# A change to a kernel

A Trainium2 kernel in raw Bass. Each change is traced through the code before it is run; then its result is given, and at the end why.

## The inputs

The reference program's inputs, by name, type and shape:

~~~text
x: float32 [4, 512, 512]
fside_BxS2xS2_0: float32 [4, 512, 512]
ctx_1024: float32 [4, 512, 256]
L0_ffn_gate_w: float32 [8, 512]
L0_ffn_w1: float32 [8, 512, 2048]
L0_ffn_b1: float32 [8, 2048]
L0_ffn_w2: float32 [8, 2048, 512]
L0_ffn_b2: float32 [8, 512]
~~~

## The kernel

This version passes the check below. Parts that the changes do not touch are left out, as marked.

~~~python
from contextlib import ExitStack
import concourse.bass as bass
from concourse import mybir
ALU = mybir.AluOpType
ACT = mybir.ActivationFunctionType
F32 = mybir.dt.float32
F32R = mybir.dt.float32r
BF16 = mybir.dt.bfloat16
U32 = mybir.dt.uint32
AX = mybir.AxisListType
ds = bass.ds
P = 128
# ... lines 13 to 28 left out
):
    B, T, D = x.shape
    O = gate_up.shape[1]
    I = ctx_w.shape[2]
    E, _, DFF = w1.shape
    TOPK = 2
    TT = T // P
    KD = D // P
    KI = I // P
# ... lines 38 to 53 stand in the diff
            return stack.enter_context(nc.sbuf_tensor(name, shape, dt))
        def sem(name):
            return ctx.enter_context(nc.semaphore(name))
        def each(name):
            return [sem(f"{name}{b}") for b in range(B)]
        slot = [ctx.enter_context(nc.psum_tensor(f"slot{i}", [P, 2, 512], F32)) for i in range(4)]
# ... lines 60 to 70 stand in the diff
        SLOTS = [uses.split() for uses in SLOT_USES]
        ALL_DRAINED = [len(uses) for uses in SLOTS]
        def place(use):
            for i, uses in enumerate(SLOTS):
# ... lines 75 to 82 stand in the diff
        neg_half = sb("neg_half", [P, 4])
        half = sb("half", [P, 4])
        euler = sb("euler", [P, TOPK * NT])
        gwt_hi = sb("gwt_hi", [P, KD, E], F32R)
        gwt_lo = sb("gwt_lo", [P, KD, E], F32R)
# ... lines 88 to 95 left out
        lk = sb("lk", [P, TOPK, NT])
        lmax = sb("lmax", [P, NT])
        lsub = sb("lsub", [P, TOPK, NT])
        lexp = sb("lexp", [P, TOPK, NT])
# ... lines 100 to 116 stand in the diff
        var_e = [batch_sb(f"var_e{c}_", [P, TT]) for c in (1, 2)]
        rstd = [batch_sb(f"rstd{c}_", [P, TT]) for c in (1, 2)]
        nmean = [batch_sb(f"nmean{c}_", [P, TT]) for c in (1, 2)]
        nmr = [batch_sb(f"nmr{c}_", [P, TT]) for c in (1, 2)]
        peak = [batch_sb("peak_x", [P, 2, KD]), batch_sb("peak_a", [P, 2, KI])]
        clip = batch_sb("clip", [P, 2, KD])
        crec = batch_sb("crec", [P, KD])
        ratio = batch_sb("ratio", [P, KD])
        sroot = batch_sb("sroot", [P, KD])
        smooth = batch_sb("smooth", [P, 2, KD])
# ... lines 127 to 149 stand in the diff
        filled = [sem(f"filled{i}") for i in range(4)]
        drained = [sem(f"drained{i}") for i in range(4)]
        dve_link = sem("dve_link")
        pool_link = sem("pool_link")
        gwt_ps, gwt_ready = sem("gwt_ps"), sem("gwt_ready")
        var_ready, rstd_ready, nmr_ready = each("var_ready"), each("rstd_ready"), each("nmr_ready")
        xn_ready, xn2_ready = each("xn_ready"), each("xn2_ready")
        ratio_ready, root_ready, smooth_ready = each("ratio_ready"), each("root_ready"), each("smooth_ready")
        srow_ready, wmul_ready = each("srow_ready"), each("wmul_ready")
# ... lines 159 to 178 stand in the diff
            sp.dma_start(gw_rows, gate_w).then_inc(gw_load, 16)
            def load_x(b):
                sp.dma_start(res[:, b * TT:(b + 1) * TT, :], x_v[b]).then_inc(x_load[b], 16)
            def load_w(b):
                sp.dma_start(wv[b][:, :, :], wt_v[b]).then_inc(w_load[b], 16)
# ... lines 184 to 191 left out
            for b in range(B):
                sp.dma_start(cv[b][:, :, :], cx_v[b]).then_inc(c_load[b], 16)
            sp.wait_ge(top_ready, 1)
# ... lines 195 to 228 stand in the diff
            for j in range(TT):
                sp.wait_ge(y_free, before + (B - 1) * TT + j + 1)
                sp.dma_start(out_v[B - 1, :, j, :], res[:, (B - 1) * TT + j, :]).then_inc(stored, 16)
            sp.wait_ge(stored, 16 * (B - 1 + TT))
        @block.gpsimd
        def _(pool):
            g = nc.gpsimd
            g.memset(ident[:, :], 0.0).then_inc(pool_link, 1)
# ... lines 237 to 321 left out
            add_residual(2, 1)
            add_residual(3, 0)
# ... lines 324 to 332 stand in the diff
            pe.wait_ge(consts_ready, 1)
            pe.wait_ge(gw_load, 16)
            for k in range(KD):
                last = t.transpose(bank[7][:, k * E:(k + 1) * E], gw_rows[:, k * P:(k + 1) * P], ident[0:E, 0:E])
            last.then_inc(gwt_ps, 1)
            pe.wait_ge(gwt_ready, 1)
            def fill(use):
                i, n = place(use)
                if n:
                    pe.wait_ge(drained[i], n)
                return slot[i], filled[i]
            def emptied(use):
                i, n = place(use)
                pe.wait_ge(drained[i], n + 1)
            def raw_weight(b, h):
                pe.wait_ge(w_load[b], 16)
                ps, full = fill(f"w.{b}.{h}")
                for k in range(H):
                    for j in range(OT):
                        at = (H * h + k) * P
                        last = t.transpose(ps[:, k, j * P:(j + 1) * P], wv[b][:, j, at:at + P], ident[:, :])
                last.then_inc(full, 1)
            def raw_context(b):
# ... lines 356 to 360 left out
                last.then_inc(full, 1)
# ... lines 362 to 387 left out
            def rounded_w(b, c, h):
# ... lines 389 to 395 left out
                last.then_inc(full, 1)
            def scale_row(b, c):
# ... lines 398 to 401 left out
                last.then_inc(full, 1)
            def product(b, c, h):
# ... lines 404 to 408 left out
                for j in range(H):
                    at = (H * h + j) * P
                    for k in range(n):
                        last = t.matmul(ps[:, j, :], xq[b][:, k, at:at + P], wq[b][:, k, :],
                                        start=(k == 0), stop=(k == n - 1))
                last.then_inc(full, 1)
            def gated(b):
                ps, full = fill(f"a.{b}")
                for j in range(TT):
                    pe.wait_ge(a_ready[b], j + 1)
                    for k in range(KI):
                        last = t.transpose(ps[:, k, j * P:(j + 1) * P], xv[b][:, j, k * P:(k + 1) * P], ident[:, :])
                last.then_inc(full, 1)
            def normed2(b, h):
                ps, full = fill(f"y.{b}.{h}")
                for j in range(TT):
                    pe.wait_ge(xn2_ready[b], j + 1)
                    for k in range(H):
                        at = (H * h + k) * P
# ... lines 428 to 442 stand in the diff
                ps, full = fill("e")
                t.matmul(ps[:, 0, 0:E], logit_sum[:, 0:1].to_broadcast([E, P]), ident[0:E, 0:E],
                         start=True, stop=True).then_inc(full, 1)
            def logit_columns():
                for i in range(4):
                    pe.wait_ge(drained[i], ALL_DRAINED[i])
                for n in range(NT):
                    last = t.transpose(bank[3][:, n * E:(n + 1) * E],
                                       wsc_row[n // TT][0:E, n % TT * P:(n % TT + 1) * P], ident[0:E, 0:E])
                last.then_inc(logcol_ps, 1)
# ... lines 453 to 541 left out
            normed2(3, 1)
            router(2)
# ... lines 544 to 595 stand in the diff
            def normalise(b, c):
                act.wait_ge(nmr_ready[b], c)
                for j in range(TT):
                    s.activation(xv[b][:, j, :], res[:, b * TT + j, :], ACT.Identity, bias=nmr[c - 1][b][:, j:j + 1],
                                 scale=rstd[c - 1][b][:, j:j + 1]).then_inc(xn_ready[b] if c == 1 else xn2_ready[b], 1)
            sums = [0]
            def summed(ins):
                sums[0] += 1
                ins.then_inc(mom_link, 1)
                act.wait_ge(mom_link, sums[0])
            def moments(b, c):
                act.wait_ge(x_load[b], 16)
                for j in range(TT):
                    ins = s.activation(xv[b][:, j, :], res[:, b * TT + j, :], ACT.Identity,
# ... lines 610 to 612 left out
                for j in range(TT):
                    ins = s.activation(xv[b][:, j, :], res[:, b * TT + j, :], ACT.Square,
                                       bias=nmean[0][b][:, j:j + 1], accum_out=mv[b][:, j, 1:2])
# ... lines 616 to 618 left out
            def drain(use):
                i, n = place(use)
                act.wait_ge(filled[i], n + 1)
                return slot[i], drained[i]
            def keep_smooth_row(b, c):
                n = D if c == 1 else I
                ps, _ = drain(f"r{c}.{b}")
                s.copy(rows[b][:, 0:n], ps[:, 1, 0:n]).then_inc(srow_ready[b], 1)
            def round_x(b, c):
                n = D if c == 1 else I
                act.wait_ge(xscale_ready[b], c)
                for j in range(TT):
                    v = xv[b][:, j, 0:n]
                    s.activation(v, v, ACT.Copy, bias=ROUND, scale=rscale[b][:, 0, j:j + 1]).then_inc(xr_ready[b], 1)
            def integers_x(b, c, h):
                act.wait_ge(wmul_ready[b], OT * c)
                ps, empty = drain(f"xq{c}.{b}.{h}" if c == 1 else f"xq2.{b}")
                s.activation(xq[b][:, H * h:H * h + H, :], ps[:, :, :], ACT.Copy, bias=-ROUND).then_inc(empty, 1)
            def integers_w(b, c, h):
                ps, empty = drain(f"wq{c}.{b}.{h}" if c == 1 else f"wq2.{b}")
                s.activation(wq[b][:, H * h:H * h + H, :], ps[:, :, :], ACT.Copy, bias=-ROUND).then_inc(empty, 1)
            def keep_scale_row(b, c):
                ps, empty = drain(f"s{c}.{b}")
                s.copy(wsc_row[b][:, :], ps[:, 0, :]).then_inc(empty, 1)
            def gate(b, h):
                i, n = place(f"p1.{b}.{h}")
# ... lines 645 to 662 stand in the diff
            moments(1, 1)
            normalise(0, 1)
# ... lines 665 to 713 left out
            integers_x(1, 2, 0)
            gate(3, 1)
# ... lines 716 to 723 stand in the diff
            keep_scale_row(2, 2)
            keep_logits(0)
            round_x(3, 2)
            keep_scale_row(3, 2)
# ... lines 728 to 772 stand in the diff
            chain = [0]
            def link(ins):
                chain[0] += 1
                ins.then_inc(dve_link, 1)
                dve.wait_ge(dve_link, chain[0])
# ... lines 778 to 780 left out
            v.tensor_tensor(gwt_lo[:, :, :], g_ps, gwt_hi[:, :, :].bitcast(F32), ALU.subtract).then_inc(gwt_ready, 1)
            def drain(use):
                i, n = place(use)
                dve.wait_ge(filled[i], n + 1)
                return slot[i], drained[i]
            def emptied(use):
                i, n = place(use)
                dve.wait_ge(drained[i], n + 1)
            def moments(b, c):
# ... lines 790 to 800 left out
                v.tensor_scalar(var_e[c - 1][b][:, :], mv[b][:, :, 1], LN_EPS, None, ALU.add).then_inc(var_ready[b], 1)
# ... lines 802 to 837 left out
            def smooth_x(b, c):
                n = D if c == 1 else I
                dve.wait_ge(srow_ready[b], c)
                ps, empty = drain(f"r{c}.{b}")
                row = ps[:, 0:1, 0:n].to_broadcast([P, TT, n])
                m = xv[b][:, :, 0:n]
                v.tensor_tensor(m, m, row, ALU.mult).then_inc(empty, 1)
# ... lines 845 to 849 left out
            def dequant(b, c, h):
                emptied(f"s{c}.{b}")
                ps, empty = drain(f"p{c}.{b}.{h}")
                dst = xv[b] if c == 1 else wv[b]
                for j in range(H):
                    ins = v.scalar_tensor_tensor(out=dst[:, H * h + j, :], in0=ps[:, j, :],
                                                 scalar=scale[b][:, 0, H * h + j:H * h + j + 1], in1=wsc_row[b][:, :],
# ... lines 857 to 867 stand in the diff
                v.tensor_reduce(logit_sum[:, :], logit_part[:, :], AX.X, ALU.add).then_inc(sum_ready, 1)
                ps, empty = drain("e")
                v.tensor_copy(sum_row[:, :], ps[:, 0, 0:E]).then_inc(empty, 1)
# ... lines 871 to 873 left out
            def pick_logits():
# ... lines 875 to 880 left out
                for k in range(TOPK):
                    link(v.tensor_tensor(picked[:, :, :], cols,
                                         onehot[:, k:k + 1, :].to_broadcast([P, NT, E]), ALU.mult))
                    link(v.tensor_reduce(lk[:, k, :], picked[:, :, :], AX.X, ALU.add))
# ... lines 885 to 897 stand in the diff
            amax_w(1, 0)
# ... lines 899 to 972 left out
            keep_lo(2, 1)
# ... lines 974 to 1030 stand in the diff
def kernel(**inputs):
    import numpy as np
# ... lines 1033 to 1036 left out
    for name in _INS:
        a = np.ascontiguousarray(inputs[name])
        arrays[f"in_{name}"] = a
        args.append(nc.dram_tensor(f"in_{name}", a.shape, mybir.dt.from_np(a.dtype), kind="ExternalInput").ap())
    args.append(nc.dram_tensor("out_x", _OUT, F32, kind="ExternalOutput").ap())
# ... lines 1042 to 1044 left out
~~~

## The check

Each version is built for the chip and then run in the instruction-level simulator with its race detector on. The run must end, and the outputs must be finite and agree with the reference within bounds. A version can fail by a data race, a semaphore race, a deadlock, NaN or inf, wrong values, a read of memory that it has not written, or a refusal by the build. The simulator fills memory that was never written with NaN and refuses most reads of bytes that still belong to an earlier tile. The race detector takes semaphore waits and drains, with what follows from them, as order. Queue order serves between TensorE's matmuls and transposes, except in the row-tile case below; on another engine it does not order a compute instruction's write after an earlier compute instruction's read, whatever the distance. It also counts as data races, when nothing orders them, two engines on one PSUM bank and 32-partition quadrant, reads included; two matmuls from different row tiles of one tiling mode into one bank and quadrant; and two Pool instructions in which different Q7 cores both read or both write the same 16 partitions, the cores being counted from each operand's start partition. A wait on an engine's compute instruction covers its earlier compute instructions. Most reads of SBUF or PSUM bytes last written under another tensor's name are refused, padding included.

## Change 1, to the kernel above

~~~diff
--- before.py
+++ after.py
@@ -38,16 +38,17 @@
     OT = O // P
     H = KD // 2
     NT = B * TT
-    FT = 4
-    GROUPS = DFF // (FT * P)
-    PAIRS = TOPK * GROUPS // 2
+    FW = 2 * P
+    EP = DFF // FW
+    PAIRS = TOPK * EP
+    NU = PAIRS * 2
     assert O == 2 * I and T == 512 and D == 512 and OT == TT == KD == 4
     x_v = x.rearrange("b (p j) d -> b p j d", j=TT)
     out_v = out.rearrange("b (p j) d -> b p j d", j=TT)
     wt_v = gate_up.rearrange("b (j p) d -> b p j d", p=P)
     cx_v = ctx_w.rearrange("b (j p) i -> b p j i", p=P)
-    w1_v = w1.rearrange("e (k p) (u f) -> e u p k f", p=P, f=P)
-    w2_v = w2.rearrange("e (u f) d -> e u f d", f=P)
+    w1_v = w1.rearrange("e (k p) (u f) -> e u p k f", p=P, f=FW)
+    w2_v = w2.rearrange("e (u r f) d -> e u f r d", r=2, f=P)
     b1_v = b1.rearrange("e (u f) -> e u f", f=P)
     with ExitStack() as ctx:
         def sb(name, shape, dt=F32, stack=ctx):
@@ -60,11 +61,11 @@
         bank = [slot[i // 2][:, i % 2, :] for i in range(8)]
         SLOT_USES = (
             ("w.3.0 c.1 x.2.1 p1.0.1 wq1.1.0 x.3.1 a.0 r1.3 p1.2.1 s1.3 wq1.3.0 xq1.3.1 p1.3.0 wq2.1 c.3 a.3 xq2.2 "
-             "r2.3 s2.3 wq2.3 p2.3.0 y.1.1 y.2.1 r.2 "),
+             "r2.3 s2.3 wq2.3 p2.3.0 y.1.1 y.2.1 r.2 e "),
             ("w.2.0 w.3.1 x.2.0 xq1.0.0 wq1.0.0 x.3.0 wq1.1.1 xq1.2.0 xq1.2.1 wq1.2.1 c.2 wq1.3.1 xq2.1 p2.1.0 "
-             "y.0.0 wq2.2 r.0 p2.2.1 p2.3.1 y.1.0 y.2.0 "),
+             "y.0.0 wq2.2 r.0 p2.2.1 p2.3.1 y.1.0 y.2.0 r.3 "),
             ("w.0.1 w.1.0 x.0.1 x.1.1 w.2.1 s1.0 r1.1 xq1.1.0 xq1.1.1 s1.1 p1.1.0 wq1.2.0 s1.2 p1.2.0 xq2.0 s2.0 "
-             "p2.0.0 a.2 s2.1 p2.1.1 xq2.3 r.1 y.3.1 r.3 e "),
+             "p2.0.0 a.2 s2.1 p2.1.1 xq2.3 r.1 y.3.1 "),
             ("w.0.0 w.1.1 x.0.0 x.1.0 r1.0 c.0 xq1.0.1 wq1.0.1 p1.0.0 r1.2 p1.1.1 r2.0 xq1.3.0 a.1 wq2.0 r2.1 "
              "p2.0.1 p1.3.1 r2.2 y.0.1 s2.2 p2.2.0 y.3.0 "),
         )
@@ -75,8 +76,11 @@
                 if use in uses:
                     return i, uses.index(use)
         res = sb("res", [P, NT, D])
-        xt_hi = sb("xt_hi", [P, KD, B * T], F32R)
-        xt_lo = sb("xt_lo", [P, KD, B * T], F32R)
+        N_OP = 14
+        B11H, B11L, B21H, B21L, B22H, B22L, T1H, T1L, T3H, T3L, T2H, T2L, T4L, T4H = range(N_OP)
+        HI_AT = ((B11H, B21H), (T1L, B22H))
+        LO_AT = ((B11L, B21L), (T3L, B22L))
+        FULL_AT = ((T2H, T4H), (T1H, T3H))
         ident = sb("ident", [P, P])
         ones = sb("ones", [P, P])
         iota8 = sb("iota8", [P, E])
@@ -100,17 +104,18 @@
         lden = sb("lden", [P, NT])
         lrec = sb("lrec", [P, NT])
         rw = sb("rw", [P, PAIRS, NT])
-        b1_rows = sb("b1_rows", [TOPK * GROUPS * FT, P])
+        b1_rows = sb("b1_rows", [NU, P])
         gelu_warm = sb("gelu_warm", [P, 1])
-        b1_col = sb("b1_col", [P, TOPK * GROUPS * FT])
+        b1_col = sb("b1_col", [P, NU])
+        b1_now = sb("b1_now", [P, 2])
         early = ExitStack()
         def batch_sb(name, shape, dt=F32):
             return [sb(f"{name}{b}", shape, dt, early) for b in range(B)]
+        xf = [sb(f"xf{tp}", [P, N_OP, H * T], F32, early) for tp in range(2)]
+        def part(tp, i, n=1):
+            return xf[tp][:, i:i + n, :].rearrange("p o t -> p (o t)")
         wv = batch_sb("wv", [P, OT, D])
         cv = batch_sb("cv", [P, OT, I])
-        xq = batch_sb("xq", [P, KD, T], BF16)
-        xv = batch_sb("xv", [P, TT, D])
-        wq = batch_sb("wq", [P, KD, O], BF16)
         wsc_row = batch_sb("wsc_row", [P, O])
         stats = batch_sb("stats", [P, TT, 6])
         mv = batch_sb("mv", [P, TT, 2])
@@ -127,23 +132,40 @@
         rmax = batch_sb("rmax", [P, 2, TT])
         scale = batch_sb("scale", [P, 2, TT])
         rscale = batch_sb("rscale", [P, 2, TT])
-        rows = [xq[b][:, :, :].bitcast(F32).rearrange("p k t -> p (k t)") for b in range(B)]
         gw_rows = wsc_row[0][0:E, :]
+        XV_AT = ((B11H, 2), (B21H, 2), (B22H, 2), (T2L, 2))
+        XQ_AT = (T2H, T1H, T3H, T2L)
+        WQ_AT = (T4H, T1L, T3L, T4L)
+        xv = [part(1, i, n).rearrange("p (j d) -> p j d", j=TT) for i, n in XV_AT]
+        rows = [part(0, i) for i in XQ_AT]
+        xq = [part(0, i).bitcast(BF16).rearrange("p (k t) -> p k t", k=KD) for i in XQ_AT]
+        wq = [part(0, i).bitcast(BF16).rearrange("p (k o) -> p k o", k=KD) for i in WQ_AT]
         early.close()
-        raw1 = sb("raw1", [P, FT, KD, P])
-        raw2 = sb("raw2", [P, FT, D])
-        w1_hi, w1_lo, w2_hi, w2_lo = [], [], [], []
-        def weight_set(h):
-            w1_hi.append(sb(f"w1_hi{h}", [P, FT, KD, P], F32R))
-            w1_lo.append(sb(f"w1_lo{h}", [P, FT, KD, P], F32R))
-            w2_hi.append(sb(f"w2_hi{h}", [P, FT, D], F32R))
-            w2_lo.append(sb(f"w2_lo{h}", [P, FT, D], F32R))
-        weight_set(0)
-        hid = [sb(f"hid{h}", [P, T]) for h in range(2)]
-        h_hi = [sb(f"h_hi{h}", [P, T], F32R) for h in range(2)]
-        h_lo = [sb(f"h_lo{h}", [P, T], F32R) for h in range(2)]
+        xo = [sb(f"xo{tp}", [P, N_OP, H, T], F32R) for tp in range(2)]
+        def whole(tp, i):
+            return xo[tp][:, i, :, :].rearrange("p k t -> p (k t)")
+        raw1 = sb("raw1", [P, KD, FW])
+        raw2 = sb("raw2", [P, 2, D])
+        ssum = sb("ssum", [P, 4, H, P])
+        a_hi = sb("a_hi", [P, 7, H, P], F32R)
+        a_lo = sb("a_lo", [P, 7, H, P], F32R)
+        w2_hi = sb("w2_hi", [P, 2, D], F32R)
+        w2_lo = sb("w2_lo", [P, 2, D], F32R)
         b2_row = sb("b2_row", [P, TOPK, D])
-        weight_set(1)
+        h_hi = sb("h_hi", [P, 4, T], F32R)
+        h_lo = sb("h_lo", [P, 4, T], F32R)
+        e1 = sb("e1", [P, T])
+        e2 = sb("e2", [P, T])
+        e3 = sb("e3", [P, T])
+        hid11 = sb("hid11", [P, T])
+        hid = (hid11, e3, e1, e2)
+        def block_a(f, h):
+            return raw1[:, H * h:H * h + H, f * P:f * P + P]
+        A11, A12, A21, A22 = block_a(0, 0), block_a(0, 1), block_a(1, 0), block_a(1, 1)
+        S1, S2, S3, S4 = (ssum[:, i, :, :] for i in range(4))
+        A_OF = (A11, S2, A12, S3, S1, A22, S4)
+        T_ORDER = (1, 3, 4, 5)
+        B_OF = ((B11H, B11L), (T2H, T2L), (B21H, B21L), (T3H, T3L), (T1H, T1L), (T4H, T4L), (B22H, B22L))
         consts_ready = sem("consts_ready")
         x_load, w_load, c_load, gw_load = each("x_load"), each("w_load"), each("c_load"), sem("gw_load")
         mom_link = sem("mom_link")
@@ -159,20 +181,24 @@
         xscale_ready, wscale_ready = each("xscale_ready"), each("wscale_ready")
         xr_ready, wr_ready = each("xr_ready"), each("wr_ready")
         silu_ready, a_ready, res_added = each("silu_ready"), each("a_ready"), each("res_added")
-        hi_ready = each("hi_ready")
+        lo_ready = each("lo_ready")
+        tsum_ready = [sem(f"tsum_ready{tp}") for tp in range(2)]
+        thi_ready = [sem(f"thi_ready{tp}") for tp in range(2)]
+        t_ready = [sem(f"t_ready{tp}") for tp in range(2)]
         sum_ready, top_ready = sem("sum_ready"), sem("top_ready")
         logcol_ps, lsub_ready, lexp_ready = sem("logcol_ps"), sem("lsub_ready"), sem("lexp_ready")
-        raw1_load = [sem(f"raw1_load{s}") for s in range(FT)]
-        raw2_load = [sem(f"raw2_load{s}") for s in range(FT)]
+        raw1_load, raw2_load = sem("raw1_load"), sem("raw2_load")
         b1_load, b2_load = sem("b1_load"), sem("b2_load")
         b1_ps, b1_ready = sem("b1_ps"), sem("b1_ready")
-        raw_in = sem("raw_in")
-        w_hi_ready, w_ready = sem("w_hi_ready"), sem("w_ready")
-        up_ready, hid_ready, h_ready = sem("up_ready"), sem("hid_ready"), sem("h_ready")
+        raw1_in, raw2_in = sem("raw1_in"), sem("raw2_in")
+        sums_ready, a_hi_ready, a_ops_ready = sem("sums_ready"), sem("a_hi_ready"), sem("a_ops_ready")
+        w2_hi_ready, w2_ready, w2_free = sem("w2_hi_ready"), sem("w2_ready"), sem("w2_free")
+        prod_done, e1_ready, comb_ready = sem("prod_done"), sem("e1_ready"), sem("comb_ready")
+        hid_ready, h_ready = sem("hid_ready"), sem("h_ready")
         y_ready, y_free = sem("y_ready"), sem("y_free")
         stored = sem("stored")
-        up_bank, y_bank = bank[0:2], bank[4:8]
-        STEPS = FT * B
+        x_bank, p_bank, w_bank, y_bank = bank[0], bank[1], bank[2], bank[4:8]
+        b1_bank = bank[3][:, 2 * P:2 * P + NU]
         block = ctx.enter_context(nc.Block())
         @block.sync
         def _(sp):
@@ -195,34 +221,30 @@
             def value_of(k):
                 return sp.value_load(top_i[0:1, k:k + 1], min_val=0, max_val=E - 1)
             expert = [value_of(0)]
-            def load_unit(e, u, s):
-                sp.dma_start(raw1[:, s, :, :], w1_v[ds(e, 1), ds(u, 1)].rearrange("e u p k f -> (e u p) k f")
-                             ).then_inc(raw1_load[s], 16)
-                sp.dma_start(raw2[:, s, :], w2_v[ds(e, 1), ds(u, 1)].rearrange("e u f d -> (e u f) d")
-                             ).then_inc(raw2_load[s], 16)
-            for s in range(FT):
-                load_unit(expert[0], s, s)
-                if s == 1:
-                    expert.append(value_of(1))
-                    for k in range(TOPK):
-                        sp.dma_start(b1_rows[k * GROUPS * FT:(k + 1) * GROUPS * FT, :],
-                                     b1_v[ds(expert[k], 1)].rearrange("e u f -> (e u) f")).then_inc(b1_load, 16)
+            def load_w1(p):
+                sp.dma_start(raw1[:, :, :], w1_v[ds(expert[p // EP], 1), p % EP].rearrange("e p k f -> (e p) k f")
+                             ).then_inc(raw1_load, 16)
+            def load_w2(p):
+                sp.dma_start(raw2[:, :, :], w2_v[ds(expert[p // EP], 1), p % EP].rearrange("e f r d -> (e f) r d")
+                             ).then_inc(raw2_load, 16)
+            load_w1(0)
+            load_w2(0)
+            expert.append(value_of(1))
+            for k in range(TOPK):
+                sp.dma_start(b1_rows[2 * k * EP:2 * (k + 1) * EP, :],
+                             b1_v[ds(expert[k], 1)].rearrange("e u f -> (e u) f")).then_inc(b1_load, 16)
             for k in range(TOPK):
                 sp.dma_start(b2_row[:, k, :], b2[ds(expert[k], 1), :].to_broadcast([P, D])).then_inc(b2_load, 16)
-            for s in range(FT):
-                sp.wait_ge(raw1_load[s], 16)
-                sp.sem_inc(raw_in, 1)
-                sp.wait_ge(raw2_load[s], 16)
-                sp.sem_inc(raw_in, 1)
-            for g in range(1, TOPK * GROUPS):
-                for s in range(FT):
-                    sp.wait_ge(w_ready, 2 * ((g - 1) * FT + s) + 2)
-                    load_unit(expert[g // GROUPS], (g % GROUPS) * FT + s, s)
-                    sp.wait_ge(raw1_load[s], 16 * (g + 1))
-                    sp.sem_inc(raw_in, 1)
-                    sp.wait_ge(raw2_load[s], 16 * (g + 1))
-                    sp.sem_inc(raw_in, 1)
-            before = TT + (TOPK * GROUPS - 1) * NT
+            for p in range(1, PAIRS):
+                sp.wait_ge(a_ops_ready, 7 * p)
+                load_w1(p)
+                sp.wait_ge(w2_ready, 2 * p)
+                load_w2(p)
+                sp.wait_ge(raw1_load, 16 * (p + 1))
+                sp.sem_inc(raw1_in, 1)
+                sp.wait_ge(raw2_load, 16 * (p + 1))
+                sp.sem_inc(raw2_in, 1)
+            before = TT + (PAIRS - 1) * NT
             for b in range(B - 1):
                 sp.wait_ge(y_free, before + (b + 1) * TT)
                 sp.dma_start(out_v[b], res[:, b * TT:(b + 1) * TT, :]).then_inc(stored, 16)
@@ -324,9 +346,74 @@
             add_residual(3, 1)
             inv_std(2, 2)
             inv_std(3, 2)
+            def kept(b, h):
+                slot_i, n = place(f"y.{b}.{h}")
+                pool.wait_ge(drained[slot_i], n + 1)
+            def operand_sums(tp, router_use):
+                even, odd = 2 * tp, 2 * tp + 1
+                slot_i, n = place(router_use)
+                kept(even, 0)
+                kept(odd, 0)
+                pool.wait_ge(filled[slot_i], n + 1)
+                g.tensor_tensor(part(tp, T1L), part(tp, T1H), part(tp, T2H), ALU.subtract).then_inc(tsum_ready[tp], 1)
+                kept(odd, 1)
+                pool.wait_ge(tsum_ready[tp], 1)
+                g.tensor_tensor(part(tp, T2L), part(tp, T3H), part(tp, T1L), ALU.subtract).then_inc(tsum_ready[tp], 1)
+                g.tensor_tensor(part(tp, T3L), part(tp, T3H), part(tp, T1H), ALU.subtract).then_inc(tsum_ready[tp], 1)
+                kept(even, 1)
+                pool.wait_ge(tsum_ready[tp], 2)
+                g.tensor_tensor(part(tp, T4L), part(tp, T4H), part(tp, T2L), ALU.subtract).then_inc(tsum_ready[tp], 1)
+            operand_sums(0, "r.1")
             pool.wait_ge(lsub_ready, TOPK)
             g.tensor_tensor(lexp[:, :, :].rearrange("p k n -> p (k n)"), euler[:, :],
                             lsub[:, :, :].rearrange("p k n -> p (k n)"), ALU.pow).then_inc(lexp_ready, 1)
+            def hid_lo(p, tp, i):
+                pool.wait_ge(hid_ready, 8 + 8 * (2 * p + tp) + 2 * i + 2)
+                g.tensor_tensor(h_lo[:, i, :], hid[i][:, :], h_hi[:, i, :].bitcast(F32), ALU.subtract
+                                ).then_inc(h_ready, 1)
+            def weight_sums(p):
+                pool.wait_ge(raw1_in, p + 1)
+                g.tensor_tensor(S1, A21, A22, ALU.add).then_inc(sums_ready, 1)
+                pool.wait_ge(sums_ready, 4 * p + 5)
+                g.tensor_tensor(S2, S1, A11, ALU.subtract).then_inc(sums_ready, 1)
+                g.tensor_tensor(S3, A11, A21, ALU.subtract).then_inc(sums_ready, 1)
+                pool.wait_ge(sums_ready, 4 * p + 6)
+                g.tensor_tensor(S4, A12, S2, ALU.subtract).then_inc(sums_ready, 1)
+            def weight_lo(p, i):
+                pool.wait_ge(a_hi_ready, 7 * p + 7 + i + 1)
+                g.tensor_tensor(a_lo[:, i, :, :], A_OF[i], a_hi[:, i, :, :].bitcast(F32), ALU.subtract
+                                ).then_inc(a_ops_ready, 1)
+            def down_lo(p, n, f):
+                pool.wait_ge(w2_hi_ready, 2 * p + 2 + n + 1)
+                g.tensor_tensor(w2_lo[:, f, :], raw2[:, f, :], w2_hi[:, f, :].bitcast(F32), ALU.subtract
+                                ).then_inc(w2_ready, 1)
+            def pair(p, first, final):
+                for i in range(4):
+                    hid_lo(p, 0, i)
+                if first:
+                    operand_sums(1, "r.3")
+                if not final:
+                    weight_sums(p)
+                    weight_lo(p, 0)
+                hid_lo(p, 1, 0)
+                if not final:
+                    weight_lo(p, 1)
+                    weight_lo(p, 2)
+                hid_lo(p, 1, 1)
+                if not final:
+                    weight_lo(p, 3)
+                hid_lo(p, 1, 2)
+                hid_lo(p, 1, 3)
+                if not final:
+                    weight_lo(p, 4)
+                    weight_lo(p, 5)
+                    weight_lo(p, 6)
+                    down_lo(p, 0, 1)
+                    down_lo(p, 1, 0)
+            pair(0, True, False)
+            with pool.Fori(1, PAIRS - 1) as p:
+                pair(p, False, False)
+            pair(PAIRS - 1, False, True)
         @block.tensor
         def _(pe):
             t = nc.tensor
@@ -428,15 +515,16 @@
                         last = t.transpose(ps[:, k, j * P:(j + 1) * P], xv[b][:, j, at:at + P], ident[:, :])
                 last.then_inc(full, 1)
             def router(b):
-                emptied(f"y.{b}.0")
-                emptied(f"y.{b}.1")
                 ps, full = fill(f"r.{b}")
-                at, n = b * T, 0
-                for k in range(KD):
-                    for a, v in ((gwt_hi, xt_hi), (gwt_hi, xt_lo), (gwt_lo, xt_hi)):
-                        last = t.matmul(ps[0:E, 0, :], a[:, k, :], v[:, k, at:at + T],
-                                        start=(n == 0), stop=(n == 3 * KD - 1))
-                        n += 1
+                n = 0
+                for h in range(KD // H):
+                    pe.wait_ge(lo_ready[b], h + 1)
+                    hi, lo = HI_AT[b % 2][h], LO_AT[b % 2][h]
+                    for k in range(H):
+                        for a, v in ((gwt_hi, hi), (gwt_hi, lo), (gwt_lo, hi)):
+                            last = t.matmul(ps[0:E, 0, :], a[:, H * h + k, :], xo[b // 2][:, v, k, :],
+                                            start=(n == 0), stop=(n == 3 * KD - 1))
+                            n += 1
                 last.then_inc(full, 1)
             def expert_sums():
                 pe.wait_ge(sum_ready, 1)
@@ -544,52 +632,65 @@
             router(3)
             expert_sums()
             logit_columns()
-            def up(group, h, f, at):
-                pe.wait_ge(w_ready, 2 * (group * FT + f) + 1)
+            def strassen(p, tp, i, dst, start, first):
+                if tp == 0:
+                    pe.wait_ge(a_ops_ready, 7 * p + i + 1)
+                if first and i in T_ORDER:
+                    pe.wait_ge(t_ready[tp], T_ORDER.index(i) + 1)
+                hi, lo = B_OF[i]
                 n = 0
-                for k in range(KD):
-                    for a, v in ((w1_hi, xt_hi), (w1_hi, xt_lo), (w1_lo, xt_hi)):
-                        last = t.matmul(up_bank[f % 2][:, :], a[h][:, f, k, :], v[:, k, ds(at, T)],
-                                        start=(n == 0), stop=(n == 3 * KD - 1))
+                for k in range(H):
+                    for a, v in ((a_hi, hi), (a_hi, lo), (a_lo, hi)):
+                        last = t.matmul(dst, a[:, i, k, :], xo[tp][:, v, k, :], start=(start and n == 0),
+                                        stop=(n == 3 * H - 1), skip_group_check=True)
                         n += 1
-                last.then_inc(up_ready, 1)
-            def down(group, h, f, b):
-                pe.wait_ge(w_ready, 2 * (group * FT + f) + 2)
-                pe.wait_ge(h_ready, group * STEPS + b * FT + f + 1)
+                last.then_inc(prod_done, 1)
+            def down(p, tp, s, i, f, start):
+                q = 2 * p + tp
+                pe.wait_ge(h_ready, 4 + 4 * q + i + 1)
                 for j in range(TT):
-                    if f == 0:
-                        pe.wait_ge(y_free, group * NT + b * TT + j + 1)
+                    if start:
+                        pe.wait_ge(y_free, 8 * q + TT * s + j + 1)
                     n = 0
                     for a, v in ((h_hi, w2_hi), (h_hi, w2_lo), (h_lo, w2_hi)):
-                        last = t.matmul(y_bank[j][:, :], a[f % 2][:, j * P:(j + 1) * P], v[h][:, f, :],
-                                        start=(f == 0 and n == 0), stop=(f == FT - 1 and n == 2),
+                        last = t.matmul(y_bank[j][:, :], a[:, i, j * P:(j + 1) * P], v[:, f, :],
+                                        start=(start and n == 0), stop=(not start and n == 2),
                                         skip_group_check=True)
                         n += 1
-                    if f == FT - 1:
+                    if not start:
                         last.then_inc(y_ready, 1)
-            def pair_of_groups(p, final):
-                for h in range(2):
-                    group = 2 * p + h
-                    with pe.Fori(0, B - 1) as b:
-                        for f in range(FT):
-                            if f < FT - 1:
-                                up(group, h, f + 1, b * T)
-                            else:
-                                up(group, h, 0, b * T + T)
-                            down(group, h, f, b)
-                    for f in range(FT):
-                        if f < FT - 1:
-                            up(group, h, f + 1, (B - 1) * T)
-                        elif not (final and h):
-                            up(group + 1, 1 - h, 0, 0)
-                        down(group, h, f, B - 1)
-            up(0, 0, 0, 0)
+                return last
+            def pair(p, first, final):
+                for tp in range(2):
+                    q = 2 * p + tp
+                    pe.wait_ge(hid_ready, 8 * q + 2)
+                    strassen(p, tp, 0, x_bank, True, first)
+                    pe.wait_ge(comb_ready, 5 * q + 4)
+                    strassen(p, tp, 1, p_bank, True, first)
+                    pe.wait_ge(e1_ready, q + 1)
+                    strassen(p, tp, 2, x_bank, False, first)
+                    pe.wait_ge(comb_ready, 5 + 5 * q + 1)
+                    strassen(p, tp, 3, p_bank, False, first)
+                    pe.wait_ge(comb_ready, 5 * q + 5)
+                    strassen(p, tp, 4, w_bank, True, first)
+                    pe.wait_ge(comb_ready, 5 + 5 * q + 2)
+                    strassen(p, tp, 5, p_bank, False, first)
+                    pe.wait_ge(comb_ready, 5 + 5 * q + 3)
+                    strassen(p, tp, 6, w_bank, False, first)
+                    if tp == 0:
+                        pe.wait_ge(w2_ready, 2 * p + 2)
+                    down(p, tp, 0, 0, 0, True)
+                    down(p, tp, 0, 2, 1, False)
+                    last = down(p, tp, 1, 1, 1, True)
+                    if tp == 1 and not final:
+                        last.then_inc(w2_free, 1)
+                    down(p, tp, 1, 3, 0, False)
             pe.wait_ge(b1_load, 16 * TOPK)
-            t.transpose(bank[2][:, 0:TOPK * GROUPS * FT], b1_rows[:, :],
-                        ident[0:TOPK * GROUPS * FT, 0:TOPK * GROUPS * FT]).then_inc(b1_ps, 1)
-            with pe.Fori(0, PAIRS - 1) as p:
-                pair_of_groups(p, False)
-            pair_of_groups(PAIRS - 1, True)
+            t.transpose(b1_bank, b1_rows[:, :], ident[0:NU, 0:NU]).then_inc(b1_ps, 1)
+            pair(0, True, False)
+            with pe.Fori(1, PAIRS - 1) as p:
+                pair(p, False, False)
+            pair(PAIRS - 1, False, True)
         @block.scalar
         def _(act):
             s = nc.scalar
@@ -645,18 +746,27 @@
                 act.wait_ge(drained[i], n + 1)
                 for j in range(H * h, H * h + H):
                     s.activation(xv[b][:, j, 0:I], xv[b][:, j, 0:I], ACT.Silu).then_inc(silu_ready[b], 1)
-            def keep_hi(b, h):
-                ps, _ = drain(f"y.{b}.{h}")
-                s.copy(xt_hi[:, H * h:H * h + H, b * T:b * T + T], ps[:, :, :]).then_inc(hi_ready[b], 1)
+            def keep_block(b, h):
+                ps, empty = drain(f"y.{b}.{h}")
+                s.copy(xo[b // 2][:, HI_AT[b % 2][h], :, :], ps[:, :, :])
+                s.copy(part(b // 2, FULL_AT[b % 2][h]), ps[:, :, :].rearrange("p k t -> p (k t)")).then_inc(empty, 1)
+            def operand_hi(tp, at, sums):
+                hi, lo = at
+                act.wait_ge(tsum_ready[tp], sums)
+                s.copy(whole(tp, hi), part(tp, lo)).then_inc(thi_ready[tp], 1)
+            def operands_hi(tp):
+                operand_hi(tp, (T2H, T2L), 2)
+                operand_hi(tp, (T3H, T3L), 3)
+                operand_hi(tp, (T1H, T1L), 3)
+                operand_hi(tp, (T4H, T4L), 4)
             def keep_logits(b):
                 ps, empty = drain(f"r.{b}")
                 s.activation(wsc_row[b][0:E, :], ps[0:E, 0, :], ACT.Copy, accum_out=logit_part[:, b:b + 1]
                              ).then_inc(empty, 1)
-            def split_hi(f):
-                act.wait_ge(raw1_load[f], 16)
-                s.copy(w1_hi[0][:, f], raw1[:, f]).then_inc(w_hi_ready, 1)
-                act.wait_ge(raw2_load[f], 16)
-                s.copy(w2_hi[0][:, f], raw2[:, f]).then_inc(w_hi_ready, 1)
+            def weight_hi(i):
+                s.copy(a_hi[:, i, :, :], A_OF[i]).then_inc(a_hi_ready, 1)
+            def down_hi(f):
+                s.copy(w2_hi[:, f, :], raw2[:, f, :]).then_inc(w2_hi_ready, 1)
             act.wait_ge(consts_ready, 1)
             s.preload_act_table(ACT.Silu)
             moments(0, 1)
@@ -716,8 +826,8 @@
             keep_smooth_row(2, 2)
             normalise(0, 2)
             round_x(2, 2)
-            keep_hi(0, 0)
-            keep_hi(0, 1)
+            keep_block(0, 0)
+            keep_block(0, 1)
             integers_x(2, 2, 0)
             integers_w(2, 2, 0)
             keep_smooth_row(3, 2)
@@ -728,45 +838,85 @@
             integers_x(3, 2, 0)
             integers_w(3, 2, 0)
             normalise(1, 2)
-            keep_hi(1, 0)
-            keep_hi(1, 1)
+            keep_block(1, 0)
+            keep_block(1, 1)
             normalise(2, 2)
             normalise(3, 2)
-            keep_hi(2, 0)
-            keep_hi(2, 1)
+            keep_block(2, 0)
+            keep_block(2, 1)
             keep_logits(1)
-            keep_hi(3, 0)
-            keep_hi(3, 1)
+            keep_block(3, 0)
+            keep_block(3, 1)
+            operand_hi(0, (T2H, T2L), 2)
             keep_logits(2)
+            operand_hi(0, (T3H, T3L), 3)
+            operand_hi(0, (T1H, T1L), 3)
+            operand_hi(0, (T4H, T4L), 4)
             keep_logits(3)
-            split_hi(0)
-            for f in range(1, FT):
-                split_hi(f)
             s.activation(gelu_warm[:, :], half[:, 0:1], ACT.Gelu_apprx_tanh)
+            act.wait_ge(raw1_load, 16)
+            weight_hi(0)
+            act.wait_ge(sums_ready, 2)
+            weight_hi(1)
+            weight_hi(2)
+            act.wait_ge(sums_ready, 4)
+            weight_hi(3)
+            weight_hi(4)
+            weight_hi(5)
+            weight_hi(6)
+            act.wait_ge(raw2_load, 16)
+            down_hi(1)
+            down_hi(0)
             act.wait_ge(b1_ps, 1)
-            s.copy(b1_col[:, :], bank[2][:, 0:TOPK * GROUPS * FT]).then_inc(b1_ready, 1)
+            s.copy(b1_col[:, :], b1_bank).then_inc(b1_ready, 1)
             act.wait_ge(b1_ready, 1)
-            def pair_of_groups(p, final):
-                for h in range(2):
-                    group = 2 * p + h
-                    with act.Fori(0, B) as b:
-                        for f in range(FT):
-                            act.wait_ge(up_ready, group * STEPS + b * FT + f + 1)
-                            col = group * FT + f
-                            bias = b1_col[:, ds(col, 1)]
-                            s.activation(hid[f % 2][:, :], up_bank[f % 2][:, :], ACT.Gelu_apprx_tanh,
-                                         bias=bias).then_inc(hid_ready, 1)
-                            s.activation(h_hi[f % 2][:, :], up_bank[f % 2][:, :], ACT.Gelu_apprx_tanh,
-                                         bias=bias).then_inc(hid_ready, 1)
-                            nxt = 1 - h
-                            if f == 2 and not (final and h):
-                                n = (group + 1) * FT + b
-                                act.wait_ge(raw_in, 2 * n + 2)
-                                s.copy(w1_hi[nxt][:, ds(b, 1)], raw1[:, ds(b, 1)]).then_inc(w_hi_ready, 1)
-                                s.copy(w2_hi[nxt][:, ds(b, 1)], raw2[:, ds(b, 1)]).then_inc(w_hi_ready, 1)
-            with act.Fori(0, PAIRS - 1) as p:
-                pair_of_groups(p, False)
-            pair_of_groups(PAIRS - 1, True)
+            def gelu(p, i, f, src):
+                bias = b1_now[:, f:f + 1]
+                s.activation(h_hi[:, i, :], src, ACT.Gelu_apprx_tanh, bias=bias).then_inc(hid_ready, 1)
+                s.activation(hid[i][:, :], src, ACT.Gelu_apprx_tanh, bias=bias).then_inc(hid_ready, 1)
+            def pair(p, first, final):
+                for tp in range(2):
+                    q = 2 * p + tp
+                    refill = tp == 1 and not final
+                    def next_hi(i):
+                        if refill:
+                            act.wait_ge(prod_done, 14 * p + 7 + i + 1)
+                            weight_hi(i)
+                    act.wait_ge(prod_done, 7 * q + 1)
+                    act.wait_ge(h_ready, 4 + 4 * q)
+                    s.copy(e1[:, :], x_bank).then_inc(e1_ready, 1)
+                    if tp == 0:
+                        s.copy(b1_now[:, :], b1_col[:, ds(2 * p, 2)]).then_inc(b1_ready, 1)
+                        act.wait_ge(b1_ready, p + 2)
+                    if refill:
+                        act.wait_ge(sums_ready, 4 * p + 8)
+                    next_hi(0)
+                    act.wait_ge(prod_done, 7 * q + 3)
+                    gelu(p, 0, 0, x_bank)
+                    next_hi(1)
+                    next_hi(2)
+                    act.wait_ge(comb_ready, 5 + 5 * q + 3)
+                    gelu(p, 1, 1, e3[:, :])
+                    next_hi(3)
+                    act.wait_ge(comb_ready, 5 + 5 * q + 4)
+                    gelu(p, 2, 1, e1[:, :])
+                    act.wait_ge(comb_ready, 5 + 5 * q + 5)
+                    gelu(p, 3, 0, e2[:, :])
+                    for i in (4, 5, 6):
+                        next_hi(i)
+                    if first and tp == 0:
+                        operands_hi(1)
+                    if refill:
+                        act.wait_ge(raw2_in, p + 1)
+                        act.wait_ge(w2_free, p + 1)
+                        down_hi(1)
+                        act.wait_ge(y_ready, 16 * p + 16)
+                        down_hi(0)
+            act.sem_inc(hid_ready, 8)
+            pair(0, True, False)
+            with act.Fori(1, PAIRS - 1) as p:
+                pair(p, False, False)
+            pair(PAIRS - 1, False, True)
         @block.vector
         def _(dve):
             v = nc.vector
@@ -857,11 +1007,16 @@
                                                  op0=ALU.mult, op1=ALU.mult)
                 ins.then_inc(empty, 1)
             def keep_lo(b, h):
-                ps, empty = drain(f"y.{b}.{h}")
-                dve.wait_ge(hi_ready[b], h + 1)
-                v.tensor_tensor(xt_lo[:, H * h:H * h + H, b * T:b * T + T], ps[:, :, :],
-                                xt_hi[:, H * h:H * h + H, b * T:b * T + T].bitcast(F32), ALU.subtract
-                                ).then_inc(empty, 1)
+                emptied(f"y.{b}.{h}")
+                tp, p = b // 2, b % 2
+                v.tensor_tensor(whole(tp, LO_AT[p][h]), part(tp, FULL_AT[p][h]),
+                                whole(tp, HI_AT[p][h]).bitcast(F32), ALU.subtract).then_inc(lo_ready[b], 1)
+            def operands_lo(tp):
+                dve.wait_ge(tsum_ready[tp], 4)
+                for n, (hi, lo) in enumerate(((T2H, T2L), (T3H, T3L), (T1H, T1L), (T4H, T4L))):
+                    dve.wait_ge(thi_ready[tp], n + 1)
+                    v.tensor_tensor(whole(tp, lo), part(tp, lo), whole(tp, hi).bitcast(F32), ALU.subtract
+                                    ).then_inc(t_ready[tp], 1)
             def choose_experts():
                 for b in range(B):
                     emptied(f"r.{b}")
@@ -885,13 +1040,27 @@
                 link(v.tensor_tensor(lmax[:, :], lk[:, 0, :], lk[:, 1, :], ALU.max))
                 for k in range(TOPK):
                     v.tensor_tensor(lsub[:, k, :], lk[:, k, :], lmax[:, :], ALU.subtract).then_inc(lsub_ready, 1)
-            def split_lo(f):
-                dve.wait_ge(w_hi_ready, 2 * f + 1)
-                v.tensor_tensor(w1_lo[0][:, f], raw1[:, f], w1_hi[0][:, f].bitcast(F32), ALU.subtract
-                                ).then_inc(w_ready, 1)
-                dve.wait_ge(w_hi_ready, 2 * f + 2)
-                v.tensor_tensor(w2_lo[0][:, f], raw2[:, f], w2_hi[0][:, f].bitcast(F32), ALU.subtract
-                                ).then_inc(w_ready, 1)
+            def weight_lo(i):
+                dve.wait_ge(a_hi_ready, i + 1)
+                v.tensor_tensor(a_lo[:, i, :, :], A_OF[i], a_hi[:, i, :, :].bitcast(F32), ALU.subtract
+                                ).then_inc(a_ops_ready, 1)
+            def weight_sum(n, dst, a, b, op):
+                v.tensor_tensor(dst, a, b, op).then_inc(sums_ready, 1)
+                dve.wait_ge(sums_ready, n)
+            def first_weights():
+                dve.wait_ge(raw1_load, 16)
+                weight_sum(1, S1, A21, A22, ALU.add)
+                weight_sum(2, S2, S1, A11, ALU.subtract)
+                weight_lo(0)
+                weight_sum(3, S3, A11, A21, ALU.subtract)
+                weight_sum(4, S4, A12, S2, ALU.subtract)
+                for i in range(1, 7):
+                    weight_lo(i)
+                dve.wait_ge(raw2_load, 16)
+                for n, f in enumerate((1, 0)):
+                    dve.wait_ge(w2_hi_ready, n + 1)
+                    v.tensor_tensor(w2_lo[:, f, :], raw2[:, f, :], w2_hi[:, f, :].bitcast(F32), ALU.subtract
+                                    ).then_inc(w2_ready, 1)
             dve.sem_inc(y_free, TT)
             amax_w(0, 0)
             amax_w(0, 1)
@@ -974,57 +1143,56 @@
             keep_lo(3, 0)
             keep_lo(3, 1)
             choose_experts()
+            operands_lo(0)
             pick_logits()
-            split_lo(0)
-            for f in range(1, FT):
-                split_lo(f)
+            first_weights()
             dve.wait_ge(lexp_ready, 1)
             link(v.tensor_tensor(lden[:, :], lexp[:, 0, :], lexp[:, 1, :], ALU.add))
             link(v.reciprocal(lrec[:, :], lden[:, :]))
             for p in range(PAIRS):
-                ins = v.tensor_tensor(rw[:, p, :], lexp[:, p * TOPK // PAIRS, :], lrec[:, :], ALU.mult)
+                ins = v.tensor_tensor(rw[:, p, :], lexp[:, p // EP, :], lrec[:, :], ALU.mult)
             link(ins)
-            def pair_of_groups(p, final):
-                for h in range(2):
-                    group = 2 * p + h
-                    last_group = final and h == 1
-                    with dve.Fori(0, B) as b:
-                        for f in range(FT):
-                            step = group * STEPS + b * FT + f
-                            dve.wait_ge(hid_ready, 2 * step + 2)
-                            v.tensor_tensor(h_lo[f % 2][:, :], hid[f % 2][:, :], h_hi[f % 2][:, :].bitcast(F32),
-                                            ALU.subtract).then_inc(h_ready, 1)
-                            nxt = 1 - h
-                            if f == 2 and not last_group:
-                                n = (group + 1) * FT + b
-                                dve.wait_ge(w_hi_ready, 2 * n + 2)
-                                v.tensor_tensor(w1_lo[nxt][:, ds(b, 1)], raw1[:, ds(b, 1)],
-                                                w1_hi[nxt][:, ds(b, 1)].bitcast(F32), ALU.subtract
-                                                ).then_inc(w_ready, 1)
-                                v.tensor_tensor(w2_lo[nxt][:, ds(b, 1)], raw2[:, ds(b, 1)],
-                                                w2_hi[nxt][:, ds(b, 1)].bitcast(F32), ALU.subtract
-                                                ).then_inc(w_ready, 1)
-                            if last_group and f < TOPK:
-                                for j in range(TT):
-                                    k = f
-                                    r = res[:, ds(b * TT + j, 1), :].rearrange("p o d -> p (o d)")
-                                    ins = v.scalar_tensor_tensor(
-                                        out=r, in0=b2_row[:, k, :], scalar=rw[:, k * (PAIRS // TOPK), ds(b * TT + j, 1)],
-                                        in1=r, op0=ALU.mult, op1=ALU.add)
-                                ins.then_inc(dve_link, 1)
-                                dve.wait_ge(dve_link, chain[0] + TOPK * b + f + 1)
+            dve.sem_inc(comb_ready, 5)
+            dve.sem_inc(h_ready, 4)
+            def pair(p, first, final):
+                for tp in range(2):
+                    q = 2 * p + tp
+                    def combine(dst, src, other):
+                        v.tensor_tensor(dst[:, :], src, other[:, :], ALU.add).then_inc(comb_ready, 1)
+                    dve.wait_ge(prod_done, 7 * q + 2)
+                    dve.wait_ge(e1_ready, q + 1)
+                    dve.wait_ge(h_ready, 4 + 4 * q)
+                    combine(e2, p_bank, e1)
+                    dve.wait_ge(prod_done, 7 * q + 4)
+                    combine(e3, p_bank, e1)
+                    dve.wait_ge(prod_done, 7 * q + 5)
+                    dve.wait_ge(comb_ready, 5 + 5 * q + 2)
+                    combine(e3, w_bank, e3)
+                    dve.wait_ge(prod_done, 7 * q + 6)
+                    combine(e1, p_bank, e1)
+                    dve.wait_ge(prod_done, 7 * q + 7)
+                    combine(e2, w_bank, e2)
+                    if tp == 1:
+                        dve.wait_ge(y_free, TT + NT * p + 2 * TT)
+                        for k in range(TOPK):
+                            r = res[:, ds(p, 1), :].rearrange("p o d -> p (o d)")
+                            weight = rw[:, k * EP, ds(p, 1)]
+                            v.scalar_tensor_tensor(out=r, in0=b2_row[:, k, :], scalar=weight, in1=r,
+                                                   op0=ALU.mult, op1=ALU.add).then_inc(dve_link, 1)
+                            dve.wait_ge(dve_link, chain[0] + TOPK * p + k + 1)
+                    for s in range(2):
                         for j in range(TT):
-                            dve.wait_ge(y_ready, group * NT + b * TT + j + 1)
-                            r = res[:, ds(b * TT + j, 1), :].rearrange("p o d -> p (o d)")
-                            ins = v.scalar_tensor_tensor(
-                                out=r, in0=y_bank[j][:, :], scalar=rw[:, p, ds(b * TT + j, 1)] if final else
-                                rw[:, ds(p, 1), ds(b * TT + j, 1)].rearrange("p a b -> p (a b)"),
-                                in1=r, op0=ALU.mult, op1=ALU.add)
-                            ins.then_inc(y_free, 1)
+                            n = (2 * tp + s) * TT + j
+                            dve.wait_ge(y_ready, NT * p + n + 1)
+                            r = res[:, n, :]
+                            v.scalar_tensor_tensor(out=r, in0=y_bank[j][:, :],
+                                                   scalar=rw[:, ds(p, 1), n:n + 1].rearrange("p a b -> p (a b)"),
+                                                   in1=r, op0=ALU.mult, op1=ALU.add).then_inc(y_free, 1)
             dve.wait_ge(b2_load, 16 * TOPK)
-            with dve.Fori(0, PAIRS - 1) as p:
-                pair_of_groups(p, False)
-            pair_of_groups(PAIRS - 1, True)
+            pair(0, True, False)
+            with dve.Fori(1, PAIRS - 1) as p:
+                pair(p, False, False)
+            pair(PAIRS - 1, False, True)
 LINKS = 44
 _INS = ["x", "fside_BxS2xS2_0", "ctx_1024", "L0_ffn_gate_w", "L0_ffn_w1", "L0_ffn_b1", "L0_ffn_w2", "L0_ffn_b2"]
 _OUT = (4, 512, 512)
~~~

### Trace

1. The diff in order, without judgement.
 - Shapes: FW = 256, EP = DFF // FW, PAIRS = TOPK * EP, NU = 2 * PAIRS. `w1_v` and `w2_v` are re-viewed.
 - SLOT_USES: `r.3` and `e` move to slots 1 and 0.
 - SBUF: `xt_hi`/`xt_lo` are replaced by 14 operand places per token pair. These are named `xf` in the early stack and `xo` afterwards. `xv`, `xq`, `wq` and `rows` become views of `xf`. The late set is new: `raw1`, `raw2`, `ssum`, `a_hi`, `a_lo`, `w2_*`, `h_*`, `e1`–`e3`, `hid11`.
 - Semaphores: `lo_ready`, `tsum_ready`, `thi_ready`, `t_ready`, `prod_done`, `comb_ready` and others. Banks: x = 0, p = 1, w = 2, b1 = part of 3, y = 4–7.
 - SP: one w1 and one w2 load per pair.
 - Pool: `operand_sums`, weight sums, and the low parts.
 - PE: `router` reads `xo`; seven products per `(p, tp)`, then `down`.
 - ScalarE: `keep_block`, `operand_hi`, weight high parts, gelu.
 - VectorE: `keep_lo`, `operands_lo`, `first_weights`, `combine`, residual adds.

2. Space. One place is 2 * 512 * 4 = 4096 B, so each `xf[tp]` is 56 KiB and the two take 112 KiB. `xo` has the same size and starts where the early stack began. The late tensors add about 66 KiB and `res` 32 KiB, about 210 KiB plus small tensors. The earlier version held `xt_*` 64, `res` 32 and an early set of at least 120 KiB, 216 KiB plus small tensors. The total shrinks, so space closes.

3. Does the product algebra hold? T1 = B12 − B11, T2 = B22 − T1, T3 = B22 − B12, and the fourth is B21 − T2. `A_OF` pairs A11·B11, S2·T2, A12·B21, S3·T3, S1·T1, A22·T4, S4·B22. `x_bank` gets products 0 and 2, which is C11. `e2` = P0+P1, `e3` = P0+P1+P3 and then + P4 = C22. `e1` becomes P0+P1+P3+P5 = C21, and `e2` ends as P0+P1+P4+P6 = C12. `gelu(p, 2, 1, e1)` and `down(p, tp, 0, 2, 1, False)` give C21 to the even batch with f = 1. The algebra closes.

4. Accumulation bits. Product 3 goes into `p_bank` with start False after product 1 started it, and product 2 into `x_bank` after product 0. The Trainium skill's PSUM page says a matmul without `first_mm` adds where the bit is set, and that a first one clears only its own bank. Banks 0, 1 and 2 are separate, so the sums stand.

5. Does aliasing of `xf` and `xo` break names? Take tp = 0. B12's high part lies in `xo` T1L; Pool overwrites T1L as `xf` only after `filled` of r.1, which follows the router's reads. Pool writes T1L, T2L, T3L and T4L under `xf`. `operand_hi` reads `part(tp, lo)` under `xf` and writes `whole(tp, hi)` under `xo`. The low part then goes to `whole(tp, lo)`, the name that PE reads. For each T the low place therefore needs the VectorE subtraction in `operands_lo(tp)` before any PE read.

6. Semaphores of the steady loop, first trips. `act.sem_inc(hid_ready, 8)`, comb 5, h 4 and `y_free` 4 are the seeds. q = 0: PE waits hid ≥ 2 (seed 8) and comb ≥ 4 (seed 5), then product 1. ScalarE waits prod ≥ 1 and h ≥ 4 and copies e1. VectorE waits prod ≥ 2 and e1 ≥ 1, so comb = 6. PE waits comb ≥ 6 for product 3, ≥ 5 for product 4, ≥ 7 for product 5, ≥ 8 for product 6. VectorE makes comb 7 after product 3, 8 after product 4, 9 and 10 after products 5 and 6. At q = 1, hid ≥ 10 is the pair of gelus from x_bank. The counts agree.

7. Weight refill. SP iteration 1 waits a_ops ≥ 7 and w2_ready ≥ 2, both made by `first_weights`, then gives raw1_in = 1 for Pool's `weight_sums(0)`. In tp = 1 ScalarE waits sums ≥ 8, and `next_hi(0)` waits prod ≥ 8, the second token pair's product 0. Pool's next `weight_lo(0, 0)` waits a_hi ≥ 8. The interleaving matches ScalarE's order, so these waits make no cycle. A last trip (`final`) drops the refill on both sides.

8. The first-pass gate in `strassen`: `if first and i in T_ORDER: pe.wait_ge(t_ready[tp], T_ORDER.index(i) + 1)`. With T_ORDER = (1, 3, 4, 5), tp = 0 waits t_ready[0] for 1, 2, 3 and 4. Its incrementer is `operands_lo`, ending in `.then_inc(t_ready[tp], 1)`. VectorE calls `operands_lo(0)` between `choose_experts()` and `pick_logits()`, four increments. tp = 0 closes.

9. Who raises t_ready[1]? For tp = 1, Pool calls `operand_sums(1, "r.3")` in the first pair, giving tsum_ready[1] = 4. ScalarE calls `operands_hi(1)` at the end of its tp = 0 trip, giving thi_ready[1] = 4. On VectorE the counterpart would be `operands_lo(1)`. The VectorE `pair(p, first, final)` is printed whole: waits, five `combine` calls, the b2 terms when tp == 1, then eight residual adds. It never uses `first` and never calls `operands_lo`. The printed start sequence has only `operands_lo(0)`. The unprinted lines belong to the earlier version too, where neither the function nor `t_ready` existed. No other `then_inc` or `sem_inc` names `t_ready`. It stays at 0 for tp = 1.

10. The consequence by hand, p = 0, tp = 1, q = 1. PE passes hid ≥ 10 and issues product 0 into `x_bank`, prod_done = 8. It passes comb ≥ 9, then calls `strassen(0, 1, 1, p_bank, True, True)`, which waits t_ready[1] ≥ 1. VectorE finishes tp = 0's residual adds and, in tp = 1, waits prod_done ≥ 9, the product PE has not issued. ScalarE copies e1, refills weight 0 and stops at prod_done ≥ 10. Pool stops at hid_lo(0, 1, 0), which needs that gelu. SP waits for a_ops ≥ 14. Every engine waits, and no remaining instruction can raise the semaphore.

11. One further place: `b1_bank` now lies in bank 3, where `logit_columns` puts its columns for `pick_logits`. PE's b1 transpose waits only `b1_load`, and no printed wait orders it after VectorE's reads of those columns. The definition of `cols` is in left-out lines, so this bank conflict is possible but not established.

12. Weighing. The tp = 1 starvation holds on every schedule and rests only on printed lines. The bank-3 question depends on an unprinted line. The forecast is a run that hangs in the first pair, with PE waiting on `t_ready[1]`.

Verdict before the run: it deadlocks (chance of passing: 3 in 100).

### Result

The version failed with a data race.

~~~text
PsumBankConflict: PSUM bank conflict (core 0): PE WRITE(slot1) and the earlier DVE READ(slot1) both use PSUM bank 3, partitions 0-31, and nothing orders them: the earlier instruction is DVE instruction #214 and engine PE is only synchronized with DVE instructions through #206.
Prior Instruction I-3565 : DVE TensorTensor wait:S[logcol_ps]>=1 out=[dt.float32@picked_set:[[128, 128], [1, 128]]] in=[dt.float32@slot1_set+512:[[1024, 128], [1, 128]], dt.float32@onehot_set:[[16, 128], [0, 16], [1, 8]]] op=AluOpType.mult  update:S[dve_link]++1
Current Instruction I-1791 :  PE Matmult wait:S[b1_load]>=32 out=[dt.float32@slot1_set+768:[[1024, 128], [1, 32]]] in=[dt.float32@ident_set:[[128, 32], [1, 32]], dt.float32@b1_rows_set:[[128, 32], [1, 128]]] start_tensor_calc=True stop_tensor_calc=True is_transpose=True tile_size=(32, 128) tile_position=(0, 0)  update:S[b1_ps]++1
~~~

## Trying a fix

Step 11 found this fault: DVE #214 is a `pick_logits` multiply reading `slot1` at 512, PE's b1 transpose writes at 768, both bank 3; PE is ordered only through #206. PE must wait for `lsub_ready`. Step 9's missing `operands_lo(1)` is mended too.

~~~diff
--- before.py
+++ after.py
@@ -687,4 +687,5 @@
                     down(p, tp, 1, 3, 0, False)
             pe.wait_ge(b1_load, 16 * TOPK)
+            pe.wait_ge(lsub_ready, TOPK)
             t.transpose(b1_bank, b1_rows[:, :], ident[0:NU, 0:NU]).then_inc(b1_ps, 1)
             pair(0, True, False)
@@ -1189,4 +1190,6 @@
                                                    scalar=rw[:, ds(p, 1), n:n + 1].rearrange("p a b -> p (a b)"),
                                                    in1=r, op0=ALU.mult, op1=ALU.add).then_inc(y_free, 1)
+                    if first and tp == 0:
+                        operands_lo(1)
             dve.wait_ge(b2_load, 16 * TOPK)
             pair(0, True, False)
~~~

`lsub_ready` reaches TOPK only after both selected-logit reads, and nothing before it waits for the b1 transpose, so the bank conflict closes without a cycle. `operands_lo(1)` comes after the first residual adds; Pool and ScalarE can supply its inputs without product 1 of tp = 1, and its four increments match `T_ORDER`. No space or seed changes. The remaining risk is a race in the steady loop that the early stop hid. Chance of passing: 77 in 100.

The patched version passed the check.

The run passed with both hunks and was not made on a chip. It confirms them together; neither was tested alone, so the hang without `operands_lo(1)` stays unshown. The patch cures the conflict and gives up overlap of the b1 transpose with the reads and the short work up to `lsub_ready`. "PE must wait for `lsub_ready`" is too strong: another wait that covers the reads, or a bank without an open reader, would do.

## Why change 1 failed

The deciding rule is in the check and in the Trainium skill's PSUM page: two engines may not access one bank and quadrant together, disjoint columns included. Before the change the b1 transpose wrote `bank[2]`, a different bank, already drained by the `ALL_DRAINED` waits; those waits precede the logit columns and cannot cover their later reader. For the second fault the rule is that a wait for a count needs an instruction that raises it, and on the printed lines nothing raised `t_ready[1]`.

On a chip. That page reports `PSUM_COLLISION` and wrong read data on a chip, so overlap there does harm. This kernel on a chip: not run.

The trace in hindsight. Step 11 met the fault and dropped it: "this bank conflict is possible but not established", because `cols` is defined out of view. The printed lines already pointed to it, though the line that makes `cols` a view of that bank is not among them: `logit_columns` writes `bank[3]`, and `pick_logits` multiplies `cols` by `onehot`.

Step 12 then ranked by certainty alone. The transpose precedes `pair(0, True, False)` in PE's order, so the race comes before the hang of step 10. A missing order is reported whatever the timing, so the race depended no more on the schedule than the hang did.

The hang of steps 9 and 10 appears real on the printed lines: nothing raises `t_ready[1]`. No run shows it, since the race ended the first one and the patched version adds `operands_lo(1)` on VectorE. Step 2 also miscounts: by the printed shapes the late tensors take 62 KiB, not about 66, and the sum is about 206 KiB plus small tensors; its conclusion stands.

To carry over. When a change moves a PSUM scratch region to another bank, list every access of another engine to that bank and its quadrants, reads and writes, even at other columns, and find the wait or drain that orders each of them against the new write. Between two faults that show at instructions of one engine, the one earlier in that engine's program order is met first.
